# A change to a kernel

A Trainium2 kernel in raw Bass. Each change is traced through the code before it is run; then its result is given, and at the end why.

## The inputs

From the reference program:

~~~python
kernel_name = 'mk_conv_preact_d1_conv_nchw256_54c41c'
_drawn_inputs = setup_inputs
def setup_inputs(seed: int = 0):
    np.random.seed(seed)
    _w = jnp.asarray
    def _rec_inputs():
        import jax
        import jax.numpy as jnp
        _gk = jax.random.key(seed)
        x = -0.0003957 + 1 * jax.random.normal(jax.random.fold_in(_gk, 1), (64, 256, 28, 28), jnp.float32)
        return x
    x = _rec_inputs()
    def _L0_conv_setup():
        import jax, jax.numpy as jnp
        import numpy as np
        from jax import lax
        K = 8
        SCALE = 100.0
        @jax.custom_vjp
        def bin_w(x):
            return jnp.sign(x)
        def _bin_w_fwd(x):
            return (jnp.sign(x), None)
        def _bin_w_bwd(_, g):
            return (g,)
        bin_w.defvjp(_bin_w_fwd, _bin_w_bwd)
        @jax.custom_vjp
        def bin_a(x):
            return jnp.sign(x)
        def _bin_a_fwd(x):
            return (jnp.sign(x), x)
        def _bin_a_bwd(x, g):
            return (g * jnp.clip(2.0 - jnp.abs(2.0 * x), 0.0, None),)
        bin_a.defvjp(_bin_a_fwd, _bin_a_bwd)
        @jax.custom_vjp
        def sdp(m, z, rv):
            return (rv @ z)[0] + m
        def _sdp_fwd(m, z, rv):
            return ((rv @ z)[0] + m, rv)
        def _sdp_bwd(rv, g):
            grad_m = g
            grad_z = rv.T @ g[None, :] * np.sqrt(SCALE)
            return (grad_m, grad_z, jnp.zeros_like(rv))
        sdp.defvjp(_sdp_fwd, _sdp_bwd)
        def _forward(x, M, Z, alpha, rv):
            N = M.size
            m = M.reshape(N)
            z = Z.reshape(K, N)
            A = m * m + jnp.sum(z * z, axis=0) / SCALE
            inv = lax.rsqrt(A)
            m_used = m + lax.stop_gradient(m * inv - m)
            z_used = z + lax.stop_gradient(z * inv - z)
            w = sdp(m_used, z_used, rv)
            bw = bin_w(w).reshape(M.shape)
            ba = bin_a(x)
            out = lax.conv_general_dilated(ba, bw, window_strides=(1, 1), padding=((1, 1), (1, 1)), dimension_numbers=('NCHW', 'OIHW', 'NCHW'))
            return out * alpha
        key = jax.random.key(seed)
        k1, k2, k3, k4, k5 = jax.random.split(key, 5)
        x = jax.random.normal(k1, (64, 256, 28, 28), dtype=jnp.float32)
        M = jax.random.normal(k2, (256, 256, 3, 3), dtype=jnp.float32)
        Z = jax.random.normal(k3, (8, 256, 256, 3, 3), dtype=jnp.float32)
        alpha = jax.random.uniform(k4, (256, 1, 1), dtype=jnp.float32)
        rv = jax.random.normal(k5, (1, 8), dtype=jnp.float32) * np.float32(1.0 / np.sqrt(SCALE))
        return {'x': x, 'M': M, 'Z': Z, 'alpha': alpha, 'rv': rv}
    _L0_conv_all = _L0_conv_setup()
    _L0_conv_in = {k: v for k, v in _L0_conv_all.items() if k in ('M', 'Z', 'alpha', 'rv', )}
    del _L0_conv_all
    return {
        "x": x,
        "L0_conv_M": _L0_conv_in["M"],
        "L0_conv_Z": _L0_conv_in["Z"],
        "L0_conv_alpha": _L0_conv_in["alpha"],
        "L0_conv_rv": _L0_conv_in["rv"],
    }
def setup_inputs(seed=0):
    import zlib
    import numpy as np
    out = dict(_drawn_inputs(seed))
    spreads = {}
    factors = {}
    for name, (base, spread) in spreads.items():
        noise = np.random.default_rng([zlib.crc32(name.encode()), seed]).standard_normal(out[name].shape)
        drawn = base * np.exp(spread * noise) if base else spread * noise
        out[name] = jnp.asarray(drawn.astype(out[name].dtype))
    for name, factor in factors.items():
        out[name] = (out[name] * factor).astype(out[name].dtype)
    return out
~~~

## The kernel

This version passes the check below. Parts that the changes do not touch are left out, as marked.

~~~python
from contextlib import ExitStack
import concourse.bass as bass
from concourse import mybir
P = 128
ALU = mybir.AluOpType
ACT = mybir.ActivationFunctionType
BF16 = mybir.dt.bfloat16
F32 = mybir.dt.float32
F32R = mybir.dt.float32r
I32 = mybir.dt.int32
I16 = mybir.dt.int16
U16 = mybir.dt.uint16
GROUPS = 32
GN_EPS = 1e-5
Z_SCALE = 100.0
PACK = 4095
FRACTION = 65536.0
TRI = 3
BODY = 4
TOP_ROWS = 17
SPLIT = 14
STAT_LEAD = 2
OWN_SLOTS = 4
ZR = 3
MR = 2
QR = 4
ACT_DRAWS = 3
def conv_preact(nc, x, M, Z, alpha, rv, out):
    N, C, H, W = x.shape
    K, CO, CI, KH, KW = Z.shape
    HALVES = C // P
    assert H == W and HALVES == 2 and CO == C and CI == C and KH == 3 and KW == 3
    TRIPLES = N // TRI
    BODIES = TRIPLES // BODY
    assert N % TRI == 1 and TRIPLES % BODY == 1 and BODIES > 3 and BODY % 2 == 0
    assert SPLIT * P < PACK / 2 and 9 * C - SPLIT * P < PACK / 2 and 9 * C * (PACK + 1) < 2 ** 24
    PIX = H * W
    HALF_PIX = PIX // 2
    PITCH = W + 1
    SPAN = H * PITCH
    TILES = TRI + 2
    TOP_PIX = TOP_ROWS * PITCH - 1
    MIDDLE = TOP_ROWS * PITCH
    REST = SPAN - 1 - MIDDLE
    HALF_SPAN = SPAN // 2
    SIDE_PIX = (REST // 2 + 1, REST // 2 - 1)
    assert REST % 4 == 2 and HALF_SPAN % PITCH == 0 and TOP_PIX % 2 == 0 and TRI * SIDE_PIX[0] <= 512 and TOP_PIX <= 512
    SLOTS = TRI * BODY
    SIGNS = (H + 2) * PITCH + 2
    TAPS = KH * KW
    CB = 32
    CW = CB * TAPS
    UNITS = HALVES * CI // CB
    LOADS = UNITS // 2
    PARTS = P // CB
    GROUP_UNITS = UNITS // HALVES
    CPG = C // GROUPS
    BLOCK = 32
    assert BLOCK % CPG == 0 and TRI * 4 <= BLOCK
    BUILD_AT = GROUP_UNITS // 2
    TAP_ROUNDS = 3
    QUAD = 32
    ROW_ORDER = (1, 0, 2)
    KQ = P // QUAD
    assert K // KQ == 2 and TAPS == 9
    CONST_STEPS = 2 * 4 + 3 + 1 + 1 + KQ
    DONE_EARLY = UNITS - 2
    PRODUCTS = HALVES * TAPS
    Z_FLOATS = ZR * K * 2 * CW
    X_FLOATS = max(SLOTS * HALVES * PIX, OWN_SLOTS * HALVES * PIX + Z_FLOATS)
    x_v = x.rearrange("n (h p) a b -> n p h (a b)", p=P)
    out_v = out.rearrange("n (h p) a b -> n p h (a b)", p=P)
    z_v = Z.rearrange("(q k) (h j o) i a b -> q h o k j (i a b)", k=KQ, j=KQ, o=QUAD)
    m_v = M.rearrange("o i a b -> o (i a b)")
    alpha_v = alpha.rearrange("(h p) a b -> h p (a b)", p=P)
    with ExitStack() as ctx:
        def sb(name, shape, dt):
            return ctx.enter_context(nc.sbuf_tensor(name, shape, dt))
        def psum(name, shape, dt):
            return ctx.enter_context(nc.psum_tensor(name, shape, dt))
        def sem(name):
            return ctx.enter_context(nc.semaphore(name))
        x_flat = sb("x_sb", [P, X_FLOATS], F32)
        signs = sb("signs", [P, 2 * TRI, HALVES, SIGNS], F32R)
        wts = sb("wts", [P, HALVES, TAPS, P], F32R)
        m_sb = sb("m_sb", [P, ZR, 2 * CW], F32)
        m_sq = sb("m_sq", [P, MR, 2 * CW], F32)
        part = sb("part", [P, TILES, 512], I32)
        whole = sb("whole", [P, 2, TRI, SPAN], I32)
        low = sb("low", [P, 2, TRI, SPAN], F32)
        rv_sb = sb("rv_sb", [P, K], F32)
        alpha_sb = sb("alpha_sb", [P, HALVES], F32)
        ident = sb("ident", [P, 3, P], BF16)
        one = sb("one", [P, P], F32)
        hundredth = sb("hundredth", [P, QUAD], F32)
        select = sb("select", [P, KQ, QUAD], F32)
        mix = sb("mix", [P, K // KQ, QUAD], F32)
        unread = sb("unread", [P, 2, PIX], BF16)
        bn = sb("bn", [P, TRI, 4, 6], F32)
        chan = sb("chan", [P, BODY, BLOCK // 4, 4], F32)
        grp = sb("grp", [P, BODY + TRI, BLOCK // 4, 4], F32)
        by_value = sb("by_value", [P, 2, BLOCK], F32)
        group_sum = sb("group_sum", [P, 2, BLOCK // CPG], F32)
        group_mean = sb("group_mean", [P, 2, BLOCK // CPG], F32)
        mean_sq = sb("mean_sq", [P, BODY, TRI, 2], F32)
        var = sb("var", [P, BODY, TRI, 2], F32)
        var_eps = sb("var_eps", [P, BODY, TRI, 2], F32)
        rstd = sb("rstd", [P, BODY, TRI, 2], F32)
        shift = sb("shift", [P, BODY, TRI, 2], F32)
        x_sb = x_flat[:, 0:SLOTS * HALVES * PIX].rearrange("p (s h f) -> p s h f", h=HALVES, f=PIX)
        z_sb = x_flat[:, OWN_SLOTS * HALVES * PIX:OWN_SLOTS * HALVES * PIX + Z_FLOATS].rearrange(
            "p (r q j f) -> p r q j f", r=ZR, q=K // KQ, j=KQ)
        z_sq = whole[:].bitcast(F32).rearrange("p r t f -> p (r t f)")[:, 0:2 * K * CW].rearrange(
            "p (k f) -> p k f", k=K)
        low_flat = low[:].rearrange("p r t f -> p (r t f)")
        inv = low_flat[:, 0:QR * CW].rearrange("p (r f) -> p r f", r=QR)
        w = low_flat[:, QR * CW:2 * QR * CW].rearrange("p (r f) -> p r f", r=QR)
        w_sign = low_flat[:, 2 * QR * CW:2 * QR * CW + HALVES * PARTS * CW].bitcast(BF16).rearrange(
            "p (c h f) -> p c h f", c=HALVES, h=HALVES)
        conv_ps = [psum(f"conv_ps{i}", [P, 512], F32) for i in range(TILES)]
        wt_ps = [psum(f"wt_ps{i}", [P, 512], F32) for i in range(3)]
        q_ps = [conv_ps[2], conv_ps[3], conv_ps[4], wt_ps[0]]
        a_ps = wt_ps[1:3]
        taps_ps = [conv_ps[1], conv_ps[1], conv_ps[1], conv_ps[2], conv_ps[3], wt_ps[1]]
        rv_loaded = sem("rv_loaded")
        alpha_loaded = sem("alpha_loaded")
        part_loaded = [[sem(f"part_loaded{p}_{i}") for i in range(ZR)] for p in range(K // KQ)]
        x_loaded = [sem(f"x_loaded{i}") for i in range(SLOTS)]
        stored = [sem(f"stored{i}") for i in range(SLOTS)]
        const_step = sem("const_step")
        borders_zero = sem("borders_zero")
        mix_step = sem("mix_step")
        z_squares_done = sem("z_squares_done")
        dve_squares_done = sem("dve_squares_done")
        m_squares_done = sem("m_squares_done")
        q_done = sem("q_done")
        a_first_done = sem("a_first_done")
        a_done = sem("a_done")
        a_full = sem("a_full")
        inv_done = sem("inv_done")
        w_done = sem("w_done")
        w_sign_done = sem("w_sign_done")
        taps_done = sem("taps_done")
        act_wts_done = sem("act_wts_done")
        dve_wts_done = sem("dve_wts_done")
        act_sums_done = sem("act_sums_done")
        dve_sums_done = sem("dve_sums_done")
        bn_step = sem("bn_step")
        grp_step = sem("grp_step")
        grp_done = sem("grp_done")
        var_step = sem("var_step")
        var_done = sem("var_done")
        rstd_done = sem("rstd_done")
        shift_done = sem("shift_done")
        signs_done = sem("signs_done")
        first_done = sem("first_done")
        rest_done = sem("rest_done")
        part_done = sem("part_done")
        whole_done = sem("whole_done")
        low_done = sem("low_done")
        out_done = sem("out_done")
        rows_done = sem("rows_done")
        def loaded(c, p):
            return part_loaded[p][c % ZR], 16 * (KQ + 1 - p) * (c // ZR + 1)
        def part_number(c, p, u=0):
            return 2 * c + p + 1 + (u if c == LOADS - 1 and p == 1 else 0)
        ALONE = (0, 1, 5)
        def alone(n):
            return len([i for i in ALONE if i < n]) if isinstance(n, int) else len(ALONE)
        def need(eng, s, value):
            if not (isinstance(value, int) and value <= 0):
                eng.wait_ge(s, value)
        def bodies(eng, body):
            body(0, BODY, True, False)
            with eng.Fori(1, BODIES - 1, 1) as r:
                body(r, BODY, False, False)
            body(BODIES - 1, BODY, False, True)
        def width(t, last):
            return 1 if last and t == BODY + 1 else 0 if last and t > BODY + 1 else TRI
        def slot_of(t, j):
            return (TRI * t + j) % SLOTS
        def laps(t, j):
            return (TRI * t + j) // SLOTS
        def columns(b):
            return TOP_PIX if b < TRI else TRI * SIDE_PIX[b - TRI] if b < TILES else HALF_SPAN
        END, ONE = BODY, BODY + 1
        FIRST = tuple(TILES + i for i in range(2 * TRI))
        LAST = tuple((END, b) for b in FIRST) + ((ONE, TILES), (ONE, TILES + 1))
        BEFORE = (TRIPLES - 1) * TRI * HALVES
        def first_tile(k):
            return 0 if isinstance(k, int) and k <= 0 else k * TILES + 1
        LAST_TILE = first_tile(TRIPLES - 1)
        def bank(b):
            return (b + 1) % TILES
        def tile_ahead(t, i, first):
            return FIRST[-1 - i] if first and t == 1 else TILES - 1 - i
        def flat_tile(v, b):
            return v if b < TRI or b >= TILES else v.rearrange("p (j f) -> p j f", j=TRI)
        def image_tile(v, b, skip=0, drop=0):
            if b < TRI:
                return v[:, b, skip:TOP_PIX - drop]
            if b >= TILES:
                j, half = divmod(b - TILES, 2)
                return v[:, j, half * HALF_SPAN + skip:(half + 1) * HALF_SPAN - drop]
            start = MIDDLE + (0, SIDE_PIX[0])[b - TRI]
            return v[:, :, start + skip:start + SIDE_PIX[b - TRI] - drop]
        def sums_of_tile(b, at, skip, drop):
            if b < TRI or b >= TILES:
                return conv_ps[at][:, skip:columns(b) - drop]
            v = conv_ps[at][:, 0:columns(b)].rearrange("p (j f) -> p j f", j=TRI)
            return v[:, :, skip:SIDE_PIX[b - TRI] - drop]
        block = ctx.enter_context(nc.Block())
        @block.sync
        def _(sp):
            def load_weights(c):
                b, h = divmod(c, HALVES)
                need(sp, q_done, 2 * (c - ZR + 1))
                need(sp, z_squares_done, 2 * (c - ZR + 1))
                need(sp, dve_squares_done, 2 * (c - ZR + 1))
                need(sp, m_squares_done, c - ZR + 1)
                cols = slice(b * 2 * CW, (b + 1) * 2 * CW)
                for kq in range(K // KQ):
                    for j in range(KQ):
                        sp.dma_start(z_sb[:, c % ZR, kq, j], z_v[kq, h, :, :, j, cols]
                                     ).then_inc(part_loaded[kq][c % ZR], 16)
                    if kq == 0:
                        sp.dma_start(m_sb[:, c % ZR], m_v[h * P:(h + 1) * P, cols]
                                     ).then_inc(part_loaded[kq][c % ZR], 16)
            def load(r, t, j, first):
                if not (first and laps(t, j) == 0):
                    sp.wait_ge(stored[slot_of(t, j)], (r + laps(t, j)) * 16)
                sp.dma_start(x_sb[:, slot_of(t, j)], x_v[r * SLOTS + TRI * t + j]).then_inc(x_loaded[slot_of(t, j)], 16)
            def store(r, t, j):
                sp.wait_ge(out_done, (r * SLOTS + TRI * t + j + 1) * HALVES)
                sp.dma_start(out_v[r * SLOTS + TRI * t + j], x_sb[:, slot_of(t, j)]).then_inc(stored[slot_of(t, j)], 16)
            for c in range(LOADS):
                load_weights(c)
                if c == 1:
                    load(0, 0, 0, True)
            for i in range(1, SLOTS):
                if i == OWN_SLOTS:
                    sp.wait_ge(q_done, UNITS)
                    sp.wait_ge(z_squares_done, part_number(LOADS - 1, 1, 1))
                    sp.wait_ge(dve_squares_done, part_number(LOADS - 1, 1, 1))
                load(0, i // TRI, i % TRI, True)
                if i == TRI:
                    for h in range(HALVES):
                        sp.dma_start(alpha_sb[:, h:h + 1], alpha_v[h]).then_inc(alpha_loaded, 16)
            def body(r, count, first, last):
                for t in range(count):
                    store(r, t, 0)
                    store(r, t, 1)
                    if width(t + BODY, last) > 0:
                        load(r, t + BODY, 0, first)
                    store(r, t, 2)
                    for j in range(1, width(t + BODY, last)):
                        load(r, t + BODY, j, first)
            bodies(sp, body)
            def store_rows(t, j, r0, r1):
                n = (BODIES - 1) * SLOTS + TRI * t + j
                sp.dma_start(out_v[n][:, :, r0 * W:r1 * W],
                             x_sb[:, slot_of(t, j), :, r0 * W:r1 * W]).then_inc(stored[slot_of(t, j)], 16)
            for j in range(TRI):
                sp.wait_ge(out_done, BEFORE + (j + 1) * HALVES)
                store_rows(END, j, 0, H)
            sp.wait_ge(rows_done, HALVES)
            store_rows(ONE, 0, 0, H // 2)
            sp.wait_ge(out_done, N * HALVES)
            store_rows(ONE, 0, H // 2, H)
            for n in range(SLOTS):
                sp.wait_ge(stored[n], 16 * (len(range(n, N, SLOTS)) + (1 if n == slot_of(ONE, 0) else 0)))
        @block.tensor
        def _(pe):
            def q_sums(c, p):
                pe.wait_ge(*loaded(c, p))
                for u in range(2):
                    unit, cols = 2 * c + u, slice(u * CW, (u + 1) * CW)
                    if p == 0:
                        need(pe, w_done, unit - 3)
                    for j in range(KQ):
                        mm = pe.matmul(q_ps[unit % 4][j * QUAD:(j + 1) * QUAD, 0:CW], mix[:, p],
                                       z_sb[:, c % ZR, p, j, cols], start=p == 0, stop=p == 1)
                    if p == 1:
                        mm.then_inc(q_done, 1)
                if p == 0:
                    for u in range(2):
                        for j in range(KQ):
                            pe.matmul(q_ps[(2 * c + u) % 4][j * QUAD:(j + 1) * QUAD, 0:CW],
                                      one[:, j * QUAD:(j + 1) * QUAD], m_sb[:, c % ZR, u * CW:(u + 1) * CW],
                                      start=False, stop=False)
            def a_sums(c, p):
                for u in range(2):
                    unit = 2 * c + u
                    pe.wait_ge(z_squares_done, part_number(c, p, u))
                    pe.wait_ge(dve_squares_done, part_number(c, p, u))
                    if p == 0:
                        need(pe, a_full, unit - 1)
                    for j in range(KQ):
                        mm = pe.matmul(a_ps[u][j * QUAD:(j + 1) * QUAD, 0:CW], hundredth[:],
                                       z_sq[:, p * KQ + j, u * CW:(u + 1) * CW], start=p == 0, stop=p == 1)
                    if p == 1:
                        mm.then_inc(a_done, 1)
                    elif u == 1:
                        mm.then_inc(a_first_done, 1)
            def pack(n, h):
                ch, g = divmod(n, TAP_ROUNDS)
                v = w_sign[:, ch, h].rearrange("p (i t) -> p t i", t=TAPS)
                for t in range(KW):
                    tap = ROW_ORDER[g] * KW + t
                    o = taps_ps[n][:, t * P:(t + 1) * P]
                    if h == 0:
                        pe.matmul(o, v[:, tap, :], ident[:, 0], start=t == 0, stop=False, skip_group_check=True)
                    else:
                        pe.matmul(o, v[:, tap, :], ident[:, 1], start=False, stop=False, skip_group_check=True)
                        mm = pe.matmul(o, v[:, tap, :], ident[:, 2], start=False, stop=True, skip_group_check=True)
                if h == 1:
                    mm.then_inc(taps_done, 1)
            def pack_early(n):
                pe.wait_ge(w_sign_done, GROUP_UNITS)
                if n == 1:
                    pe.wait_ge(dve_wts_done, 1)
                if n == 2:
                    pe.wait_ge(act_wts_done, 1)
                pack(n, 0)
                pack(n, 1)
            def products(t, b, at, n0, n1):
                for n in range(n0, n1):
                    ch, place = divmod(n, TAPS)
                    row, kw = divmod(place, KW)
                    kh = ROW_ORDER[row]
                    skip = W if kh == 0 and (b < TRI or b >= TILES and (b - TILES) % 2 == 0) else 0
                    drop = W if kh == KH - 1 and (b == TRI + 1 or b >= TILES and (b - TILES) % 2 == 1) else 0
                    shift_by = kh * PITCH + kw
                    e = image_tile(signs[:, t % 2 * TRI:(t % 2 + 1) * TRI, ch, shift_by:shift_by + SPAN], b, skip,
                                   drop)
                    mm = pe.matmul(sums_of_tile(b, at, skip, drop), wts[:, ch, kh * KW + kw], e, start=n == 0,
                                   stop=n == PRODUCTS - 1, skip_group_check=True)
                return mm
            def first_products(t, b, at, images, number, begun=0):
                need(pe, low_done, number - TILES + 1)
                if begun < TAPS:
                    pe.wait_ge(signs_done, images * HALVES - 1)
                    products(t, b, at, begun, TAPS)
                pe.wait_ge(signs_done, images * HALVES)
                products(t, b, at, TAPS, SPLIT).then_inc(first_done, 1)
            def rest_products(t, b, at, number):
                pe.wait_ge(part_done, number + 1)
                products(t, b, at, SPLIT, PRODUCTS).then_inc(rest_done, 1)
            pe.wait_ge(const_step, CONST_STEPS)
            pe.wait_ge(mix_step, K)
            for c in range(LOADS):
                for p in range(K // KQ):
                    q_sums(c, p)
                    a_sums(c, p)
                if BUILD_AT <= c < BUILD_AT + TAP_ROUNDS:
                    pack_early(c - BUILD_AT)
            pe.wait_ge(act_wts_done, 1)
            pe.wait_ge(dve_wts_done, 2)
            pe.wait_ge(signs_done, 1)
            products(0, FIRST[0], 0, 0, TAPS)
            pe.wait_ge(w_done, DONE_EARLY)
            pe.wait_ge(w_sign_done, DONE_EARLY)
            pack(TAP_ROUNDS, 0)
            pack(TAP_ROUNDS + 1, 0)
            pe.wait_ge(a_full, UNITS - 1)
            pack(TAP_ROUNDS + 2, 0)
            pe.wait_ge(w_sign_done, UNITS)
            for n in range(TAP_ROUNDS, HALVES * TAP_ROUNDS):
                pack(n, 1)
            products(0, FIRST[1], 1, 0, TAPS)
            def first_triple():
                pe.wait_ge(act_wts_done, 3)
                first_products(0, FIRST[0], 0, 1, 0, TAPS)
                first_products(0, FIRST[1], 1, 1, 1, TAPS)
                pe.wait_ge(act_wts_done, 4)
                rest_products(0, FIRST[0], 0, 0)
                rest_products(0, FIRST[1], 1, 1)
                for i in range(2, 2 * TRI):
                    first_products(0, FIRST[i], i % TILES, i // 2 + 1, i)
                    if i > 2:
                        rest_products(0, FIRST[i - 1], (i - 1) % TILES, i - 1)
            def body(r, count, first, last):
                for t in range(count):
                    k = r * BODY + t
                    if first and t == 0:
                        first_triple()
                        continue
                    for b in range(TILES):
                        number = first_tile(k) + b
                        first_products(t, b, bank(b), k * TRI + min(b + 1, TRI), number)
                        if b == 0:
                            rest_products(t - 1, tile_ahead(t, 0, first), bank(TILES - 1), number - 1)
                        else:
                            rest_products(t, b - 1, bank(b - 1), number - 1)
            bodies(pe, body)
            for i, (t, b) in enumerate(LAST):
                images = N if t == ONE else N - TRI + (b - TILES) // 2
                first_products(t, b, bank(i), images, LAST_TILE + i)
                t, b = LAST[i - 1] if i > 0 else (END - 1, TILES - 1)
                rest_products(t, b, bank(i - 1), LAST_TILE + i - 1)
            rest_products(ONE, TILES + 1, bank(len(LAST) - 1), LAST_TILE + len(LAST) - 1)
        @block.scalar
        def _(act):
            act.dma_start(rv_sb[:], rv.to_broadcast([P, K])).then_inc(rv_loaded, 16)
            def part_squares(c, p, c0=0, c1=2 * CW):
                act.wait_ge(*loaded(c, p))
                if p == 0:
                    need(act, a_first_done, c)
                else:
                    need(act, a_done, 2 * c)
                nc.scalar.activation(z_sq[:, p * KQ:p * KQ + ACT_DRAWS, c0:c1], z_sb[:, c % ZR, p, 0:ACT_DRAWS, c0:c1],
                                     ACT.Square).then_inc(z_squares_done, 1)
            def unit_inv(c):
                act.wait_ge(a_full, c + 1)
                need(act, w_done, c - QR + 1)
                nc.scalar.activation(inv[:, c % QR], m_sq[:, c // 2 % MR, c % 2 * CW:(c % 2 + 1) * CW],
                                     ACT.Abs_reciprocal_sqrt).then_inc(inv_done, 1)
            def unit_sign(c):
                act.wait_ge(w_done, c + 1)
                b, h = divmod(c // 2, HALVES)
                ch, slot = divmod(b * 2 + c % 2, PARTS)
                nc.scalar.activation(w_sign[:, ch, h, slot * CW:(slot + 1) * CW], w[:, c % QR],
                                     ACT.Sign).then_inc(w_sign_done, 1)
            def copy_taps(n):
                ch, g = divmod(n, TAP_ROUNDS)
                act.wait_ge(taps_done, n + 1)
                nt = TAPS // TAP_ROUNDS
                g = ROW_ORDER[g]
                nc.scalar.activation(wts[:, ch, g * nt:(g + 1) * nt].rearrange("p t o -> p (t o)"),
                                     taps_ps[n][:, 0:nt * P], ACT.Copy).then_inc(act_wts_done, 1)
            def sums(r, t, j, block=None):
                block = t % BODY if block is None else block
                act.wait_ge(x_loaded[slot_of(t, j)], (r + laps(t, j) + 1) * 16)
                n = r * SLOTS + TRI * t + j
                need(act, act_sums_done, (n - alone(n)) * 2)
                x0 = x_sb[:, slot_of(t, j), 0]
                nc.scalar.activation(unread[:, 0], x0, ACT.Copy, scale=1.0 / PIX,
                                     accum_out=chan[:, block, j, 0:1]).then_inc(act_sums_done, 1)
                nc.scalar.activation(unread[:, 1], x0, ACT.Square, scale=1.0 / W,
                                     accum_out=chan[:, block, j, 1:2]).then_inc(act_sums_done, 1)
            def deviation(g, t, j0, j1):
                act.wait_ge(var_done, g + 1)
                nc.scalar.activation(rstd[:, t % BODY, j0:j1], var_eps[:, t % BODY, j0:j1],
                                     ACT.Abs_reciprocal_sqrt).then_inc(rstd_done, 1)
            def half_signs(k, g, t, j, h):
                act.wait_ge(shift_done, g + 1)
                need(act, rest_done, first_tile(k - 1))
                o = signs[:, t % 2 * TRI + j, h, PITCH:(H + 1) * PITCH].rearrange(
                    "p (a b) -> p a b", b=PITCH)[:, :, 1:W + 1]
                nc.scalar.activation(o, x_sb[:, slot_of(t, j), h].rearrange("p (a b) -> p a b", b=W), ACT.Sign,
                                     bias=shift[:, t % BODY, j, h:h + 1],
                                     scale=rstd[:, t % BODY, j, h:h + 1]).then_inc(signs_done, 1)
            def image_signs(k, g, t, j):
                for h in range(HALVES):
                    half_signs(k, g, t, j, h)
            def fraction(b, at, number):
                act.wait_ge(first_done, number + 1)
                need(act, whole_done, number - TILES + 1)
                nc.scalar.activation(part[:, at, 0:columns(b)], conv_ps[at][:, 0:columns(b)], ACT.Copy,
                                     scale=-FRACTION / PACK, bias=FRACTION / 2).then_inc(part_done, 1)
            for c in range(LOADS - 1):
                part_squares(c, 0)
                if c >= 1:
# ... lines 464 to 468 left out
                if c >= 1:
                    unit_sign(2 * c - 2)
                    unit_sign(2 * c - 1)
                if c == LOADS - 4:
                    deviation(0, 0, 0, 1)
                    act.wait_ge(borders_zero, 3)
                if c == LOADS - 3:
                    half_signs(0, 0, 0, 0, 0)
                if c == LOADS - 2:
                    half_signs(0, 0, 0, 0, 1)
            part_squares(LOADS - 1, 0)
            unit_inv(UNITS - 4)
            unit_inv(UNITS - 3)
            part_squares(LOADS - 1, 1, 0, CW)
            part_squares(LOADS - 1, 1, CW, 2 * CW)
            unit_sign(UNITS - 4)
            unit_inv(UNITS - 2)
# ... lines 486 to 539 left out
            def body(r, count, first, last):
                for t in range(count):
                    k = r * BODY + t
                    if first and t == 0:
                        first_triple()
                        continue
                    if first and t == 1:
                        second_triple()
                        continue
                    if first and t == 2:
                        third_triple()
                        continue
                    later, then = width(t + STAT_LEAD, last), width(t + 1, last)
                    for b in range(TILES):
# ... lines 554 to 558 left out
                        if 2 <= b < 2 + then:
                            image_signs(k + 1, k + 3, t + 1, b - 2)
            bodies(act, body)
            for i, (t, b) in enumerate(LAST):
                fraction(b, bank(i), LAST_TILE + i)
# ... lines 564 to 568 left out
        def _(pool):
            made = [0]
            def after(ins):
                made[0] += 1
                ins.then_inc(const_step, 1)
                pool.wait_ge(const_step, made[0])
            after(nc.gpsimd.memset(select[:], 0.0))
            for k in range(KQ):
                after(nc.gpsimd.affine_select(out=select[:, k], in_=select[:, k], compare_op=ALU.not_equal, fill=1.0,
                                              base=-k, pattern=[[-KQ, QUAD]], channel_multiplier=1))
            after(nc.gpsimd.memset(one[:], 0.0))
            after(nc.gpsimd.affine_select(out=one[:], in_=one[:], compare_op=ALU.not_equal, fill=1.0, base=0,
                                          pattern=[[-1, P]], channel_multiplier=1))
            after(nc.gpsimd.memset(hundredth[:], 1.0 / Z_SCALE))
            after(nc.gpsimd.affine_select(out=hundredth[:], in_=hundredth[:], compare_op=ALU.is_ge, fill=0.0, base=0,
                                          pattern=[[-KQ, QUAD]], channel_multiplier=1))
            after(nc.gpsimd.affine_select(out=hundredth[:], in_=hundredth[:], compare_op=ALU.is_ge, fill=0.0,
                                          base=KQ - 1, pattern=[[KQ, QUAD]], channel_multiplier=-1))
            for k, value in enumerate((1.0, PACK + 1.0, -1.0)):
                after(nc.gpsimd.memset(ident[:, k], 0.0))
                after(nc.gpsimd.affine_select(out=ident[:, k], in_=ident[:, k], compare_op=ALU.not_equal, fill=value,
                                              base=0, pattern=[[-1, P]], channel_multiplier=1))
            after(nc.gpsimd.memset(chan[:], 0.0))
            border = signs[:].bitcast(F32).rearrange("p s h f -> p (s h) f")
            rows = border[:, :, PITCH:(H + 1) * PITCH].rearrange("p n (a b) -> p n a b", b=PITCH)
            nc.gpsimd.memset(border[:, :, 0:PITCH], 0.0).then_inc(borders_zero, 1)
            nc.gpsimd.memset(rows[:, :, :, 0:1], 0.0).then_inc(borders_zero, 1)
            nc.gpsimd.memset(border[:, :, (H + 1) * PITCH:SIGNS], 0.0).then_inc(borders_zero, 1)
            def variance(g, t, j0, j1, spot=None):
                pool.wait_ge(grp_done, g + 1)
                v = slice(j0, j1)
                spot = t % BODY if spot is None else spot
                mean = grp[:, spot, v, 0:4:2]
                nc.gpsimd.tensor_tensor(mean_sq[:, t % BODY, v], mean, mean, ALU.mult).then_inc(var_step, 1)
                pool.wait_ge(var_step, g * 2 + 1)
                nc.gpsimd.tensor_tensor(var[:, t % BODY, v], grp[:, spot, v, 1:4:2], mean_sq[:, t % BODY, v],
                                        ALU.subtract).then_inc(var_step, 1)
            for i in range(TRI):
                variance(i, 0, i, i + 1, BODY + i)
            def body(r, count, first, last):
                for t in range(count):
                    if width(t + 1, last) > 0:
                        variance(r * BODY + t + 3, t + 1, 0, width(t + 1, last))
            bodies(pool, body)
            variance(TRIPLES + 2, ONE, 0, 1)
        @block.vector
        def _(dve):
            dve.wait_ge(rv_loaded, 16)
            dve.wait_ge(const_step, 1 + KQ)
            for kq in range(K // KQ):
                nc.vector.tensor_scalar(mix[:, kq], select[:, 0], rv_sb[:, kq * KQ:kq * KQ + 1], None,
                                        ALU.mult).then_inc(mix_step, 1)
            for k in range(1, KQ):
                for kq in range(K // KQ):
                    dve.wait_ge(mix_step, (k - 1) * (K // KQ) + kq + 1)
                    nc.vector.scalar_tensor_tensor(out=mix[:, kq], in0=select[:, k],
                                                   scalar=rv_sb[:, kq * KQ + k:kq * KQ + k + 1], in1=mix[:, kq],
                                                   op0=ALU.mult, op1=ALU.add).then_inc(mix_step, 1)
            def part_squares(c, p, c0=0, c1=2 * CW):
                dve.wait_ge(*loaded(c, p))
                if p == 0:
                    need(dve, a_first_done, c)
                else:
                    need(dve, a_done, 2 * c)
                z = z_sb[:, c % ZR, p, ACT_DRAWS:KQ, c0:c1]
                nc.vector.tensor_tensor(z_sq[:, p * KQ + ACT_DRAWS:(p + 1) * KQ, c0:c1], z, z,
                                        ALU.mult).then_inc(dve_squares_done, 1)
            def m_squares(c):
                need(dve, inv_done, 2 * (c - MR + 1))
                nc.vector.tensor_tensor(m_sq[:, c % MR], m_sb[:, c % ZR], m_sb[:, c % ZR],
                                        ALU.mult).then_inc(m_squares_done, 1)
            def unit_a_sum(c):
                dve.wait_ge(a_done, c + 1)
                dve.wait_ge(m_squares_done, c // 2 + 1)
                m = m_sq[:, c // 2 % MR, c % 2 * CW:(c % 2 + 1) * CW]
                nc.vector.tensor_tensor(m, a_ps[c % 2][:, 0:CW], m, ALU.add).then_inc(a_full, 1)
            def unit_w(c):
                dve.wait_ge(inv_done, c + 1)
                dve.wait_ge(q_done, c + 1)
                need(dve, w_sign_done, c - QR + 1)
                nc.vector.tensor_tensor(w[:, c % QR], q_ps[c % 4][:, 0:CW], inv[:, c % QR],
                                        ALU.mult).then_inc(w_done, 1)
            def copy_taps(n):
                ch, g = divmod(n, TAP_ROUNDS)
                dve.wait_ge(taps_done, n + 1)
                nt = TAPS // TAP_ROUNDS
                g = ROW_ORDER[g]
                nc.vector.tensor_copy(wts[:, ch, g * nt:(g + 1) * nt].rearrange("p t o -> p (t o)"),
                                      taps_ps[n][:, 0:nt * P]).then_inc(dve_wts_done, 1)
            def steps(n):
                return alone(n) * 6 + (n - alone(n)) * 3
            def stats_of_both(i, q0, q1):
                dve.wait_ge(x_loaded[i], 16)
                for q in range(q0, q1):
                    h, a = divmod(q, 2)
                    nc.vector.bn_stats(bn[:, i % TRI, q],
                                       x_sb[:, i, h, a * HALF_PIX:(a + 1) * HALF_PIX]).then_inc(bn_step, 1)
# ... lines 666 to 678 left out
            def half_stats(r, t, j):
                dve.wait_ge(x_loaded[slot_of(t, j)], (r + laps(t, j) + 1) * 16)
                for a in range(2):
                    nc.vector.bn_stats(bn[:, j, a], x_sb[:, slot_of(t, j), 1, a * HALF_PIX:(a + 1) * HALF_PIX]
                                       ).then_inc(bn_step, 1)
                dve.wait_ge(bn_step, steps(r * SLOTS + TRI * t + j) + 2)
            def half_sums(r, t, j, block=None):
                c = chan[:, t % BODY if block is None else block, j]
                n = steps(r * SLOTS + TRI * t + j)
                nc.vector.bn_aggr(c[:, 2:4], bn[:, j, 0:2].rearrange("p c k -> p (c k)")).then_inc(bn_step, 1)
                dve.wait_ge(bn_step, n + 3)
                nc.vector.scalar_tensor_tensor(out=c[:, 3:4], in0=c[:, 2:3], scalar=c[:, 2:3], in1=c[:, 3:4],
                                               op0=ALU.mult, op1=ALU.add).then_inc(dve_sums_done, 1)
            def sums(r, t, j, between):
                half_stats(r, t, j)
                between()
                half_sums(r, t, j)
            def bounded(g, t, j0, j1):
                dve.wait_ge(var_step, (g + 1) * 2)
                nc.vector.tensor_scalar(var_eps[:, t % BODY, j0:j1], var[:, t % BODY, j0:j1], 0.0, GN_EPS, ALU.max,
                                        ALU.add).then_inc(var_done, 1)
            def group_turn(g, t, images, block=None):
                need(dve, act_sums_done, (images - alone(images)) * 2)
                dve.wait_ge(dve_sums_done, images)
                nc.vector.transpose(by_value[:, t % 2], chan[:, t % BODY if block is None else block].rearrange("p j k -> p (j k)")
                                    ).then_inc(grp_step, 1)
            def group_add(g, t):
                dve.wait_ge(grp_step, g * 3 + 1)
                nc.vector.reduce_sum(group_sum[:, t % 2], by_value[:, t % 2].rearrange("p (g c) -> p g c", c=CPG),
                                     axis=mybir.AxisListType.X).then_inc(grp_step, 1)
            def group_scale(g, t):
                dve.wait_ge(grp_step, g * 3 + 2)
                nc.vector.tensor_scalar(group_mean[:, t % 2], group_sum[:, t % 2], 1.0 / CPG, None,
                                        ALU.mult).then_inc(grp_step, 1)
            def group_back(g, t, spot=None):
                spot = t % BODY if spot is None else spot
                dve.wait_ge(grp_step, g * 3 + 3)
                nc.vector.transpose(grp[:, spot].rearrange("p (g c) k -> p g (c k)", c=CPG // 4),
                                    group_mean[:, t % 2].unsqueeze(2).to_broadcast([P, BLOCK // CPG, CPG])
                                    ).then_inc(grp_done, 1)
            def negative_mean(g, t, j0, j1, spot=None):
                spot = t % BODY if spot is None else spot
                dve.wait_ge(rstd_done, g + 1)
                nc.vector.scalar_tensor_tensor(out=shift[:, t % BODY, j0:j1], in0=grp[:, spot, j0:j1, 0:4:2],
                                               scalar=-1.0, in1=rstd[:, t % BODY, j0:j1], op0=ALU.mult,
                                               op1=ALU.mult).then_inc(shift_done, 1)
            def high(v):
                return v.bitcast(I16)[..., 1::2]
            def high_sum(k, t, b, at, number):
                dve.wait_ge(rest_done, number + 1)
                need(dve, out_done, (k - 1) * TRI * HALVES)
                fractions = part[:, at, 0:columns(b)].bitcast(U16)[:, 0::2]
                nc.vector.scalar_tensor_tensor(out=image_tile(whole[:, t % 2], b),
                                               in0=flat_tile(conv_ps[at][:, 0:columns(b)], b),
                                               scalar=FRACTION / PACK, in1=flat_tile(fractions, b), op0=ALU.mult,
                                               op1=ALU.add).then_inc(whole_done, 1)
            def low_sum(k, t, b, at, number):
                dve.wait_ge(whole_done, number + 1)
                nc.vector.scalar_tensor_tensor(out=image_tile(low[:, t % 2], b),
                                               in0=image_tile(high(whole[:, t % 2]), b), scalar=-float(PACK),
                                               in1=flat_tile(conv_ps[at][:, 0:columns(b)], b), op0=ALU.mult,
                                               op1=ALU.add).then_inc(low_done, 1)
            def tile_sums(k, t, b, at, number):
                high_sum(k, t, b, at, number)
                low_sum(k, t, b, at, number)
            def outputs(t, j, tiles, done, r0=0, r1=H):
                dve.wait_ge(low_done, tiles)
                for h, v in ((1, high(whole[:, t % 2, j])), (0, low[:, t % 2, j])):
                    v = v.rearrange("p (a b) -> p a b", b=PITCH)[:, r0:r1, 0:W]
                    o = x_sb[:, slot_of(t, j), h].rearrange("p (a b) -> p a b", b=W)[:, r0:r1]
                    ins = nc.vector.scalar_tensor_tensor(out=o, in0=v, scalar=alpha_sb[:, h:h + 1], in1=o, op0=ALU.mult,
                                                         op1=ALU.add)
                    if done is not None:
                        ins.then_inc(done, 1)
            def group_steps(g, t, images, spot, block=None):
                group_turn(g, t, images, block)
                group_add(g, t)
                group_scale(g, t)
                group_back(g, t, spot)
            for c in range(LOADS - 1):
                part_squares(c, 0)
                m_squares(c)
# ... lines 761 to 768 left out
                if c == 3:
                    sums_of_both(0)
                    group_steps(0, 0, 1, BODY)
                if c == LOADS - 4:
                    bounded(0, 0, 0, 1)
                unit_a_sum(2 * c)
                unit_a_sum(2 * c + 1)
                if c == LOADS - 4:
                    negative_mean(0, 0, 0, 1, BODY)
            part_squares(LOADS - 1, 0)
            m_squares(LOADS - 1)
            unit_w(UNITS - 4)
            unit_w(UNITS - 3)
            part_squares(LOADS - 1, 1, 0, CW)
            part_squares(LOADS - 1, 1, CW, 2 * CW)
            copy_taps(2)
            unit_a_sum(UNITS - 2)
# ... lines 786 to 816 left out
                def groups():
                    group_steps(g, t + 1, images, (t + 1) % BODY)
                def ahead(i):
                    tile_sums(t - 1, t - 1, tile_ahead(t, i, True), bank(TILES - 1 - i), start - 1 - i)
# ... lines 821 to 842 left out
            def body(r, count, first, last):
                for t in range(count):
                    k = r * BODY + t
                    if first and t == 0:
                        first_triple()
                        continue
# ... lines 849 to 853 left out
                    for b in range(TILES):
                        if b == 0:
                            group_turn(k + 3, t + 1, k * TRI + TRI + then)
                        if b == 1:
                            group_back(k + 3, t + 1)
                        if b >= 2 and b - 2 < later and b > 2:
                            sums(r, t + STAT_LEAD, b - 2, lambda: tile_sums(k, t, b - 2, bank(b - 2), start + b - 2))
                        elif b >= 2:
                            tile_sums(k, t, b - 2, bank(b - 2), start + b - 2)
                        elif b == 0 and later > 0:
                            sums(r, t + STAT_LEAD, 0, lambda: tile_sums(k - 1, t - 1, TILES - 2, bank(TILES - 2),
                                                                        start - 2))
                        else:
                            tile_sums(k - 1, t - 1, TILES - 2 + b, bank(TILES - 2 + b), start + b - 2)
                        if 1 <= b < 1 + TRI:
# ... lines 869 to 886 left out
            for i, (t, b) in enumerate(LAST):
# ... lines 888 to 895 left out
                if half == 0:
                    outputs(t, j, end, rows_done if t == ONE else None, 0, H // 2)
                else:
                    outputs(t, j, end, out_done, H // 2, H)
_INS = ['x', 'L0_conv_M', 'L0_conv_Z', 'L0_conv_alpha', 'L0_conv_rv']
def kernel(**inputs):
# ... lines 902 to 907 left out
    for name in _INS:
        a = _np.ascontiguousarray(inputs[name])
        arrays[f"in_{name}_dram"] = a
        args.append(nc.dram_tensor(f"in_{name}_dram", a.shape, _mybir.dt.from_np(a.dtype), kind="ExternalInput").ap())
    args.append(nc.dram_tensor("out_0_dram", inputs["x"].shape, _mybir.dt.float32, kind="ExternalOutput").ap())
    conv_preact(nc, *args)
    r = _run(nc, [arrays], core_ids=[0])
    return r.results[0]["out_0_dram"]
~~~

## The check

Each version is built for the chip and then run in the instruction-level simulator with its race detector on. The run must end, and the outputs must be finite and agree with the reference within bounds. A version can fail by a data race, a semaphore race, a deadlock, NaN or inf, wrong values, a read of memory that it has not written, or a refusal by the build. The simulator fills memory that was never written with NaN and refuses most reads of bytes that still belong to an earlier tile. The race detector takes semaphore waits and drains, with what follows from them, as order. Queue order serves between TensorE's matmuls and transposes, except in the row-tile case below; on another engine it does not order a compute instruction's write after an earlier compute instruction's read, whatever the distance. It also counts as data races, when nothing orders them, two engines on one PSUM bank and 32-partition quadrant, reads included; two matmuls from different row tiles of one tiling mode into one bank and quadrant; and two Pool instructions in which different Q7 cores both read or both write the same 16 partitions, the cores being counted from each operand's start partition. A wait on an engine's compute instruction covers its earlier compute instructions. Most reads of SBUF or PSUM bytes last written under another tensor's name are refused, padding included.

## Change 1, to the kernel above

~~~diff
--- before.py
+++ after.py
@@ -160,8 +160,9 @@
         low_done = sem("low_done")
         out_done = sem("out_done")
         rows_done = sem("rows_done")
-        def loaded(c, p):
-            return part_loaded[p][c % ZR], 16 * (KQ + 1 - p) * (c // ZR + 1)
+        def loaded(c, p, u=0):
+            late = 16 * KQ * u if c == LOADS - 1 and p == 1 else 0
+            return part_loaded[p][c % ZR], 16 * (KQ + 1 - p) * (c // ZR + 1) + late
         def part_number(c, p, u=0):
             return 2 * c + p + 1 + (u if c == LOADS - 1 and p == 1 else 0)
         ALONE = (0, 1, 5)
@@ -220,6 +221,13 @@
                 need(sp, m_squares_done, c - ZR + 1)
                 cols = slice(b * 2 * CW, (b + 1) * 2 * CW)
                 for kq in range(K // KQ):
+                    if c == LOADS - 1 and kq == 1:
+                        for u in range(2):
+                            for j in range(KQ):
+                                sp.dma_start(z_sb[:, c % ZR, kq, j, u * CW:(u + 1) * CW],
+                                             z_v[kq, h, :, :, j, (2 * b + u) * CW:(2 * b + u + 1) * CW]
+                                             ).then_inc(part_loaded[kq][c % ZR], 16)
+                        break
                     for j in range(KQ):
                         sp.dma_start(z_sb[:, c % ZR, kq, j], z_v[kq, h, :, :, j, cols]
                                      ).then_inc(part_loaded[kq][c % ZR], 16)
@@ -272,9 +280,9 @@
         @block.tensor
         def _(pe):
             def q_sums(c, p):
-                pe.wait_ge(*loaded(c, p))
                 for u in range(2):
                     unit, cols = 2 * c + u, slice(u * CW, (u + 1) * CW)
+                    pe.wait_ge(*loaded(c, p, u))
                     if p == 0:
                         need(pe, w_done, unit - 3)
                     for j in range(KQ):
@@ -349,9 +357,10 @@
             pe.wait_ge(const_step, CONST_STEPS)
             pe.wait_ge(mix_step, K)
             for c in range(LOADS):
-                for p in range(K // KQ):
-                    q_sums(c, p)
-                    a_sums(c, p)
+                q_sums(c, 0)
+                a_sums(c, 0)
+                q_sums(c, 1)
+                a_sums(c, 1)
                 if BUILD_AT <= c < BUILD_AT + TAP_ROUNDS:
                     pack_early(c - BUILD_AT)
             pe.wait_ge(act_wts_done, 1)
@@ -403,7 +412,7 @@
         def _(act):
             act.dma_start(rv_sb[:], rv.to_broadcast([P, K])).then_inc(rv_loaded, 16)
             def part_squares(c, p, c0=0, c1=2 * CW):
-                act.wait_ge(*loaded(c, p))
+                act.wait_ge(*loaded(c, p, c0 // CW))
                 if p == 0:
                     need(act, a_first_done, c)
                 else:
@@ -625,7 +634,7 @@
                                                    scalar=rv_sb[:, kq * KQ + k:kq * KQ + k + 1], in1=mix[:, kq],
                                                    op0=ALU.mult, op1=ALU.add).then_inc(mix_step, 1)
             def part_squares(c, p, c0=0, c1=2 * CW):
-                dve.wait_ge(*loaded(c, p))
+                dve.wait_ge(*loaded(c, p, c0 // CW))
                 if p == 0:
                     need(dve, a_first_done, c)
                 else:
~~~

### Trace

1. The diff, hunk by hunk.
   - `loaded` gains `u` and adds `late = 16 * KQ * u` for the last load's second part; it touches `part_loaded[1][...]` thresholds only.
   - `load_weights` splits the DMAs for `c == LOADS - 1`, `kq == 1` into two column halves of four DMAs each; they write `z_sb` and increment `part_loaded[1][c % ZR]`.
   - `q_sums` moves its wait inside the `u` loop.
   - The tensor engine's `p` loop is unrolled by hand.
   - ACT's and DVE's `part_squares` wait on `loaded(c, p, c0 // CW)`.

2. Constants. CB = 32 and TAPS = 9 give CW = 288. UNITS = 2 * 256 / 32 = 16 and LOADS = 8. K = 8 and KQ = 4, so K // KQ = 2, and ZR = 3. The last load is c = 7, with c % ZR = 1, b = 3, h = 1.

3. Bounds and shapes of the new DMAs. The sources are columns (6 + u) * 288 to (7 + u) * 288, so 1728:2016 and 2016:2304. The row is 256 * 9 = 2304 long, so the end is exact. The old slice was 3 * 576 = 1728 to 2304, the same bytes. The destination `z_sb[:, 1, 1, j, u*288:(u+1)*288]` has 128 partitions by 288 floats, against a source of 32 by 4 by 288, the same form as before. The two halves cover all 576 columns for each of the four `j`. Nothing is left unwritten and nothing is written twice.

4. Does `break` drop the m_sb DMA? That DMA is under `if kq == 0`, and kq = 0 runs the old path first. `break` leaves only the kq loop at its final trip. All of part 0 is intact: 5 DMAs, 80 per turn, matching `16 * (KQ + 1 - 0)`.

5. Semaphore totals. `part_loaded[1][1]` receives 64 from c = 1, 64 from c = 4 and 8 * 16 = 128 from c = 7, for a final 256. `loaded(7, 1, 0)` gives 16 * 4 * (7 // 3 + 1) = 192. `loaded(7, 1, 1)` gives 192 + 64 = 256. Both values are reachable, so no wait hangs on a count. For c = 1 the value is 64 and for c = 4 it is 128, unchanged. For c = 0 the semaphore is index 0, with value 64.

6. Callers of `c0 // CW`. A default call has c0 = 0, so u = 0. The last load is `part_squares(LOADS - 1, 1, 0, CW)` with u = 0, then `part_squares(LOADS - 1, 1, CW, 2 * CW)` with u = 1. `part_squares(LOADS - 1, 0)` has p = 0, so late = 0. Each call names the half that it reads, if the count means that half.

7. Slot reuse. Before load 7, SP waits for `q_done` >= 2 * (7 - 3 + 1) = 10 and `z_squares_done` and `dve_squares_done` >= 10. The load-4 readers of slot 1 are units 8 and 9, whose `q_done` reaches 10, and their squares have part_number(4, 1) = 10. The earlier readers of the slot have finished before the new DMAs start. The c = 4 increments were also waited for by those readers, so the semaphore stands at 128 when c = 7's first DMA is issued.

8. Is the wait for 192 met only by the u = 0 group? SP issues, with nothing between them:
   `for u in range(2): for j in range(KQ): sp.dma_start(...).then_inc(part_loaded[kq][c % ZR], 16)`.
   All eight DMAs can be in flight together on one semaphore. Starting from 128, the wait for 192 needs 64 increments out of 128 outstanding. Each DMA's 16 comes as separate +1 writes from SDMA engines that finish independently. The Trainium skill's page "DMA: Bandwidth & Descriptors" states that with two in-flight DMAs on one semaphore, early completions of the later fill the count of the earlier, and that completion is not FIFO per issuing engine.

9. A concrete schedule. Engines 0 to 7 finish all eight DMAs, giving 8 * 8 = 64, while engines 8 to 15 have finished none. The semaphore reads 192. The u = 0 columns are still missing the shares of engines 8 to 15, that is, 64 partitions. The wait passes anyway. Three instructions then read: PE's `q_sums(7, 1)` at u = 0, ACT's square of `z_sb[:, 1, 1, 0:3, 0:288]` and DVE's product of `z_sb[:, 1, 1, 3:4, 0:288]`.

10. Does any other wait close it? Before `part_squares(7, 1, 0, CW)`, ACT and DVE wait for `a_done` 14, which concerns load 6. PE's waits in `a_sums(7, 0)` are on squares of part 0. Part 0 of load 7 uses `part_loaded[0][1]`, a different semaphore, and says nothing of part 1. SP waits on nothing between the two groups. The suspicion stands.

11. Was the old code exposed in the same way? Before, the c = 7 increments totalled 64 and the wait was for all of them: 192 was the full total of every DMA issued on that semaphore, so no subset could meet it. The same holds at 64 and 128, since the next load on the semaphore is issued only after its readers. The fault is new with the split.

12. The remaining places. In `q_sums` for c < 7 the second wait repeats the same value, which is harmless. For p = 0 the matmuls of `m_sb` come after the waits. The hand-unrolled order is q(0), a(0), q(1), a(1), identical to the loop. At c = 7 the u = 0 matmuls increment `q_done` to 15 before the u = 1 wait; `unit_w(14)` needs exactly 15 and reads q_ps[2], which that group closed with stop. The u = 1 matmuls write q_ps[3], another bank. The wait for 256 is the full total, and is sound. SP's wait for `q_done` at 16 still covers both halves before x loads reuse the space.

13. Weighing. Shapes, totals and liveness hold. The one fault is the intermediate wait at 192, which increments of either group can meet. It also leaves the u = 0 reads unordered with their DMA writes, a data race as a consequence. The root, and what the detector can name at the wait itself, is the ambiguous count. The forecast is a failure by a semaphore race, with a data race on `z_sb` as the second candidate. A pass would need DMAs of one queue to be taken as completing in order, which the skill denies.

Verdict before the run: it fails with a semaphore race (chance of passing: 8 in 100).

### Result

The version failed with a semaphore race.

~~~text
SemaphoreRace: Activation (I-2804) waits for semaphore $106 part_loaded1_1 >= 192, which can be met by SP (I-141) (incremented it to 144), SP (I-142) (incremented it to 160), SP (I-143) (incremented it to 176), SP (I-144) (incremented it to 192) and also by SP (I-145) (incremented it to 208), SP (I-146) (incremented it to 224), SP (I-147) (incremented it to 240), SP (I-148) (incremented it to 256): on hardware the wait may pass after either.
~~~

## Trying a fix

Step 8 found this fault and step 9 its schedule: `part_loaded1_1` stands at 128, and either four of the eight DMAs, I-141 to I-144 or I-145 to I-148, can supply the 64 increments behind `>= 192`. The column halves need separate counts; no other printed wait shares the slip.

~~~diff
--- before.py
+++ after.py
@@ -125,4 +125,5 @@
         rv_loaded = sem("rv_loaded")
         alpha_loaded = sem("alpha_loaded")
+        last_half_loaded = sem("last_half_loaded")
         part_loaded = [[sem(f"part_loaded{p}_{i}") for i in range(ZR)] for p in range(K // KQ)]
         x_loaded = [sem(f"x_loaded{i}") for i in range(SLOTS)]
@@ -162,6 +163,7 @@
         rows_done = sem("rows_done")
         def loaded(c, p, u=0):
-            late = 16 * KQ * u if c == LOADS - 1 and p == 1 else 0
-            return part_loaded[p][c % ZR], 16 * (KQ + 1 - p) * (c // ZR + 1) + late
+            if c == LOADS - 1 and p == 1 and u == 1:
+                return last_half_loaded, 16 * KQ
+            return part_loaded[p][c % ZR], 16 * (KQ + 1 - p) * (c // ZR + 1)
         def part_number(c, p, u=0):
             return 2 * c + p + 1 + (u if c == LOADS - 1 and p == 1 else 0)
@@ -227,5 +229,5 @@
                                 sp.dma_start(z_sb[:, c % ZR, kq, j, u * CW:(u + 1) * CW],
                                              z_v[kq, h, :, :, j, (2 * b + u) * CW:(2 * b + u + 1) * CW]
-                                             ).then_inc(part_loaded[kq][c % ZR], 16)
+                                             ).then_inc(loaded(c, kq, u)[0], 16)
                         break
                     for j in range(KQ):
~~~

The first half now ends `part_loaded1_1` at 192, and the second half ends `last_half_loaded` at 64. Each wait therefore needs every increment issued on its semaphore, and the u = 1 readers on PE, ACT and DVE have already waited for u = 0. Slot reuse remains guarded by `q_done` and the two square counts. One added semaphore is a small risk; a fault hidden behind the first message remains possible, but a pass is likely. Chance of passing: 91 in 100.

The patched version passed the check.

The pass confirms that a separate count for the second column half cures the fault, though the patched version was not run on a chip. All eight DMAs stay in flight together and the u = 0 readers still start without the u = 1 columns, so nothing of the change is given up. The cost is one more semaphore.

## Why change 1 failed

The deciding rule comes from the Trainium skill's DMA page: each SDMA engine that a DMA uses posts its own +1, so a later DMA's early completions can fill an earlier one's count. Before the change, each threshold was the full total of the DMAs issued on its semaphore so far, and that protected these waits.

A chip could be harmed too: the skill page reports stale partitions on trn2 from this pattern. This kernel's own failure on a chip is not run.

The trace in hindsight. The trace's forecast was right, and steps 5 and 8 decided it.

Step 9 has one false count, "Three instructions then read". `q_sums` at `u = 0` issues one matmul per `j` in `range(KQ)`, so four matmuls, ACT's square and DVE's product make six. The finding does not depend on it. Step 10 is incomplete about `a_sums(7, 0)`: besides the squares of part 0, PE waits there for `a_full` 13 and 14. Those count sums of earlier units, so they say nothing of part 1 of load 7 and its conclusion holds.

The first result settles step 13's doubt about which fault is named: it is the semaphore wait, not a race on `z_sb`. No step that carries the finding rests on left-out lines.

To carry over. When several DMAs share a semaphore, as when a load is split so that readers can start on its first part, check whether each wait needs the full total of all DMAs that can be in flight on that semaphore. If a later group can fill the count, give the two groups separate semaphores, or order the later group after the wait or after the increments that the wait counts.
